# A change to a kernel

A Trainium2 kernel in raw Bass. Each change is traced through the code before it is run; then its result is given, and at the end why.

## The inputs

From the reference program:

~~~python
kernel_name = 'mk_hybrid_d1_jaxref_r8_c68f3c'
~~~

The reference program's inputs, by name, type and shape:

~~~text
L0_attn_a_x: float32 [4, 512, 128]
L0_attn_a_norm_w: float32 [2, 128]
L0_attn_a_in_proj_w: float32 [2, 512, 128]
L0_attn_a_conv_w: float32 [2, 256, 4]
L0_attn_a_conv_b: float32 [2, 256]
L0_attn_a_x_proj_w: float32 [2, 40, 256]
L0_attn_a_dt_w: float32 [2, 256, 8]
L0_attn_a_dt_b: float32 [2, 256]
L0_attn_a_A_log: float32 [2, 256, 16]
L0_attn_a_Dp: float32 [2, 256]
L0_attn_a_out_w: float32 [2, 128, 256]
L0_attn_b_Wq: float32 [128, 64]
L0_attn_b_Wk: float32 [128, 64]
L0_attn_b_Wg1: float32 [128, 16]
L0_attn_b_Wg2: float32 [16, 64]
L0_attn_b_Wv: float32 [128, 128]
L0_attn_b_Wg: float32 [128, 128]
L0_attn_b_bg: float32 [128]
L0_attn_b_Wo: float32 [128, 128]
L0_ffn_gate_w: float32 [8, 128]
L0_ffn_w1: float32 [8, 128, 512]
L0_ffn_b1: float32 [8, 512]
L0_ffn_w2: float32 [8, 512, 128]
L0_ffn_b2: float32 [8, 128]
~~~

## The kernel

This version passes the check below. Parts that the changes do not touch are left out, as marked.

~~~python
from contextlib import ExitStack
import numpy as np
import concourse.bass as bass
from concourse import mybir
P = 128
D = 128
B, SEQ = 4, 512
TOK = B * SEQ
NCH = 4
CH = TOK // NCH
LAYERS = 2
HALVES = 2
NST = 16
DTR = 8
KCONV = 4
BETA = 0.6
QTOK = 1024
SPAN = 64
UNITS = TOK // SPAN
UPB = SEQ // SPAN
GRP = 4
EXP, DFF, CAP = 8, 512, 320
SLOTS = EXP * CAP
NBLK = TOK // P
ST = SLOTS // P
GS = 4
NT = 3
FJ = DFF // P
HEADS, DK, DV = 16, 4, 8
GT = HEADS * DK * DV // P
EPS = 1e-5
FAR = 4096.0
# ... lines 33 to 35 left out
ALU = mybir.AluOpType
ACT = mybir.ActivationFunctionType
AX = mybir.AxisListType
SM = {}
# ... lines 40 to 45 left out
SMALL = _at
C_ID, C_AVG, C_AVG8, C_TRI, C_ONE, C_RAMP, C_EBASE, C_MASK, C_IOTA, C_CENTRE = range(10)
NCONST = 10
XW = 3 * 2 * NST + DTR
GQ, GK, GV, GG, GO, GG1, GEND = 0, 512, 1024, 1536, 1664, 1792, 1808
NORMS = [(True, None), (False, 0), (False, 1), (True, None), (True, None)]
def pieces(e):
    a = e * CAP
    out = []
    while a < (e + 1) * CAP:
        n = min(P - a % P, (e + 1) * CAP - a)
        out.append((a // P, a % P, n, a - e * CAP))
        a += n
    return out
def centred_before(k):
    return sum(c for c, _ in NORMS[:k])
def build(nc, io):
    with ExitStack() as ctx:
        def sb(name, shape, dt=F32):
            return ctx.enter_context(nc.sbuf_tensor(name, shape, dt))
        sems = {}
        def sem(name):
            if name not in sems:
                sems[name] = ctx.enter_context(nc.semaphore(name))
            return sems[name]
        X = sb("X", [P, TOK])
        F = sb("F", [P, 8 * TOK])
        BIG = sb("BIG", [P, 12 * TOK])
        STK = sb("STK", [P, TOK], BF16)
        SEL = sb("SEL", [P, NST, P], BF16)
        AUX = sb("AUX", [P, TOK])
        WIN = sb("WIN", [P, LAYERS, 4 * P])
        XPW = sb("XPW", [P, LAYERS, HALVES, XW])
        DTW = sb("DTW", [P, LAYERS, HALVES * P])
        WOUT = sb("WOUT", [P, LAYERS, HALVES, P])
        SMT = sb("SMT", [P, SMALL])
        CST = sb("CST", [P, NCONST, P])
        NEGA = sb("NEGA", [P, LAYERS * HALVES, NST])
        RTS = sb("RTS", [P, 9, NBLK])
        IDX = sb("IDX", [P, ST], U32)
        A0 = sb("A0", [P, HALVES * NST * (UNITS + 1)])
        PS = ctx.enter_context(nc.psum_tensor("PS", [P, 8, CH], F32))
        ident = CST[:, C_ID, :]
        avg_all = CST[:, C_AVG, :]
        W1 = BIG[:, 0:2 * TOK].rearrange("p (e f) -> p e f", e=EXP)
        W2 = BIG[:, 2 * TOK:4 * TOK].rearrange("p (e j d) -> p e j d", e=EXP, j=FJ)
        RT = AUX[:, 0:10 * P].rearrange("p (i d) -> p i d", d=P)
        def tile(k):
            return BIG[:, (4 + k) * TOK:(5 + k) * TOK]
        XN = tile(7)
        def small(name, k=0):
            return SMT[:, SM[name] + k:SM[name] + k + 1]
        def ch(ap, c):
            return ap[:, c * CH:(c + 1) * CH]
        def flat(ap):
            return ap.rearrange("p a b -> p (a b)")
        xs = F[:, 0:2 * TOK].rearrange("p (m t) -> p m t", m=HALVES)
        zs = F[:, 2 * TOK:4 * TOK].rearrange("p (m t) -> p m t", m=HALVES)
        delta = F[:, 4 * TOK:6 * TOK].rearrange("p (m t) -> p m t", m=HALVES)
        u = F[:, 6 * TOK:8 * TOK].rearrange("p (m t) -> p m t", m=HALVES)
        Y = u
        def slot(par, k):
            return BIG[:, (9 * par + k) * 1024:(9 * par + k + 1) * 1024].rearrange("p (m t) -> p m t", m=HALVES)
        def xpad(par):
            return BIG[:, (9 * par + 7) * 1024:(9 * par + 7) * 1024 + HALVES * (SEQ + 3)].rearrange(
                "p (m t) -> p m t", m=HALVES)
        def split_rest(par):
            return slot(par, 6)[0:96, 0, :]
        def split_mid(par):
            return slot(par, 5)[0:96, 0, :].bitcast(BF16)[:, 0:CH]
        def rank(par):
            return slot(par, 6)[:, 1, :]
        dec = [BIG[:, g * 8192:(g + 1) * 8192].rearrange("p (m j n t) -> p m j n t", m=HALVES, j=GRP, n=NST) for g in (0, 1)]
        state = BIG[:, 16384:18432].rearrange("p (m n t) -> p m n t", m=HALVES, n=NST)
        prod = [BIG[:, 18432 + k * 2048:20480 + k * 2048].rearrange("p (m n t) -> p m n t", m=HALVES, n=NST) for k in (0, 1)]
        rbm = [BIG[0:SPAN + NST, 22528 + k * 1024:23552 + k * 1024] for k in (0, 1)]
        ut = [AUX[0:SPAN + NST, k * 256:(k + 1) * 256] for k in (0, 1)]
        us = [AUX[:, 512 + k * 128:640 + k * 128].rearrange("p (m t) -> p m t", m=HALVES) for k in (0, 1)]
        bt = AUX[0:SPAN, 768:768 + UNITS * NST].rearrange("p (i n) -> p i n", n=NST)
        carry = AUX[:, 1280:1312].rearrange("p (m n) -> p m n", m=HALVES)
        zero_w = AUX[0:SPAN + NST, 1312:1328]
        one_e = BIG[:, 9216:13312].rearrange("p (m t) -> p m t", m=HALVES)
        above = BIG[:, 18432:22528].rearrange("p (m t) -> p m t", m=HALVES)
        a0 = A0[:, :].rearrange("p (m n i) -> p m n i", m=HALVES, n=NST)
        rows_in = F[:, 0:SLOTS].rearrange("p (k d) -> p k d", d=P)
        rows_out = F[:, 3072:3072 + SLOTS].rearrange("p (k d) -> p k d", d=P)
        xdisp = F[:, 6144:6144 + SLOTS]
        hid = [F[:, 8704 + k * FJ * CAP:8704 + (k + 1) * FJ * CAP].rearrange("p (j s) -> p j s", j=FJ) for k in (0, 1)]
        xtok = F[:, 11264:11264 + TOK].rearrange("p (k d) -> p k d", d=P)
        fetched = F[:, 13312:13312 + TOK].rearrange("p (k d) -> p k d", d=P)
        diag = tile(3).rearrange("p (k d) -> p k d", d=P)
        row_hot = tile(0)[:, 0:TOK // 2].bitcast(BF16).rearrange("p (k d) -> p k d", d=P)
        passed = RT[:, 0:3, :].rearrange("p a b -> p (a b)")[:, 0:NBLK * (ST + 1)].rearrange("p (b h) -> p b h", h=ST + 1)
        tile_hot = RT[:, 3:6, :].rearrange("p a b -> p (a b)")[:, 0:NBLK * ST].bitcast(BF16).rearrange(
            "p (b i h) -> p b i h", i=2, h=ST)
# ... lines 141 to 144 left out
        GC = F[:, 8192:8192 + 2 * GT * P + HEADS * DK]
        GW = F[:, 9472:9472 + GEND]
        RED = GC[:, 0:GT * P].rearrange("p (g m) -> p g m", g=GT)
        SPR = GC[:, GT * P:2 * GT * P].rearrange("p (g m) -> p g m", g=GT)
        WG2 = GC[:, 2 * GT * P:2 * GT * P + HEADS * DK]
        token_dram = [nc.dram_tensor(f"tokens{k}", (TOK, D), F32, kind="Internal").ap() for k in (0, 1)]
        result_dram = [nc.dram_tensor(f"results{k}", (TOK, D), F32, kind="Internal").ap() for k in (0, 1)]
        def norm_input(k, c):
            if k == 0:
                return [(sem("x_loaded"), 16)]
            if k == 1:
                return [(sem("norm_out"), c + 1)]
            if k == 2:
                return [(sem("outproj_added"), c + 1)]
            if k == 3:
                return [(sem("moe_added"), c + 1)]
            return [(sem("o_copied"), c // 2 + 1)]
        def norm_buffers(k):
            src = tile(6) if k == 4 else X[:, :]
            dst = X[:, :] if k == 0 else (tile(6) if k == 4 else XN[:, :])
            t = {1: 4, 2: 0}.get(k, 3)
            return src, dst, tile(t), tile(t + 1), tile(t + 2)
        def norm_pe(pe, k):
            src, _, _, sq, _ = norm_buffers(k)
            avg = CST[:, C_AVG8, :] if k == 4 else avg_all
            if NORMS[k][0]:
                for c in range(NCH):
                    for s, v in norm_input(k, c):
                        pe.wait_ge(s, v)
                    pe.matmul(PS[:, c, :], avg, ch(src, c), start=True, stop=True).then_inc(sem("mean_ps"), 1)
            for c in range(NCH):
                pe.wait_ge(sem("squared"), NCH * k + c + 1)
                pe.matmul(PS[:, 4 + c, :], avg, ch(sq, c), start=True, stop=True).then_inc(sem("var_ps"), 1)
# ... lines 178 to 209 left out
        def rows_until(k, h):
            return NT * EXP * k + sum(1 for e in range(EXP) for tl, _, _, _ in pieces(e) if tl <= h)
        def norm_done(k, c=NCH - 1):
            return NCH * k + c + 1
        eps_tile = sb("EPSC", [P, 2])
        eps_col = eps_tile[:, 0:1]
        block = ctx.enter_context(nc.Block())
        @block.sync
        def _(sp):
# ... lines 219 to 221 left out
            sp.dma_start(WIN[:, :, :], io["w_in"]).then_inc(sem("mamba_loaded"), 16)
            sp.dma_start(XPW[:, :, :, :], io["w_x"]).then_inc(sem("mamba_loaded"), 16)
            sp.dma_start(DTW[96:96 + DTR + 1, :, :], io["w_dt"]).then_inc(sem("mamba_loaded"), 16)
            sp.dma_start(WOUT[:, :, :, :], io["w_out"]).then_inc(sem("mamba_loaded"), 16)
# ... lines 226 to 240 left out
            for k in (0, 1):
                for c in range(NCH):
                    sp.wait_ge(sem("token_rows"), NBLK * k + 4 * (c + 1))
                    sp.dma_start(token_dram[k][c * CH:(c + 1) * CH, :].rearrange("(j p) d -> p j d", p=P),
                                 xtok[:, 4 * c:4 * c + 4, :]).then_inc(sem("tokens_stored"), 16)
                sp.wait_ge(sem("scattered"), 16 * ST * (k + 1))
# ... lines 247 to 253 left out
            for c in range(NCH):
                sp.wait_ge(sem("moe_added"), NCH + c + 1)
                sp.dma_start(io["out"][:, c * CH:(c + 1) * CH], ch(X[:, :], c)).then_inc(sem("out_stored"), 16)
            sp.wait_ge(sem("tokens_stored"), 16 * NCH * 2)
            sp.wait_ge(sem("results_zeroed"), 32)
# ... lines 259 to 261 left out
        def _(pool):
# ... lines 263 to 266 left out
            for L in range(LAYERS):
# ... lines 268 to 271 left out
                for par in (0, 1):
                    nc.gpsimd.memset(xpad(par)[:, :, 0:KCONV - 1], 0.0).then_inc(sem("pads_set"), 1)
                    pool.wait_ge(sem("pads_set"), 4 * L + 2 * par + 1)
                    nc.gpsimd.memset(rank(par)[96:P, :], 1.0).then_inc(sem("pads_set"), 1)
                    pool.wait_ge(sem("pads_set"), 4 * L + 2 * par + 2)
                if L == 0:
                    nc.gpsimd.memset(zero_w, 0.0).then_inc(sem("zero_set"), 1)
                def split(c):
                    q = NCH * L + c
                    pool.wait_ge(sem("split_rest"), q + 1)
                    rest, mid = split_rest(c % 2), split_mid(c % 2)
                    part = slice(c * CH, (c + 1) * CH)
                    nc.gpsimd.tensor_copy(mid, rest).then_inc(sem("split_mid"), 1)
                    pool.wait_ge(sem("split_mid"), q + 1)
                    nc.gpsimd.tensor_copy(STK[32:64, part], mid[32:64, :]).then_inc(sem("split_done"), 1)
                    pool.wait_ge(sem("split_done"), 2 * q + 1)
                    nc.gpsimd.tensor_tensor(STK[64:96, part], rest[64:96, :], mid[64:96, :], ALU.subtract).then_inc(sem("split_done"), 1)
                    pool.wait_ge(sem("split_done"), 2 * q + 2)
                def sp_rest(c):
                    part = slice(c * CH, (c + 1) * CH)
                    pool.wait_ge(sem("sp_low"), NCH * L + c + 1)
                    pool.wait_ge(sem("sp_max"), NCH * L + c + 1)
                    nc.gpsimd.tensor_tensor(above[:, :, part], above[:, :, part], delta[:, :, part], ALU.subtract).then_inc(sem("sp_rest"), 1)
                for c in range(NCH - 1):
# ... lines 296 to 301 left out
                def inputs_of(s, base):
                    if not (isinstance(base, int) and base + s < 2):
                        pool.wait_ge(sem("ut_ps"), U0 + base + s - 1)
                    at = (base + s) * SPAN
                    sl = slice(at, at + SPAN) if isinstance(at, int) else bass.ds(at, SPAN)
                    nc.gpsimd.tensor_tensor(us[s % 2], delta[:, :, sl], xs[:, :, sl], ALU.mult).then_inc(sem("us_ready"), 1)
                def rows_of_b(s, base):
                    if not (isinstance(base, int) and base + s < 2):
                        pool.wait_ge(sem("v1_ps"), U0 + base + s - 1)
                        pool.wait_ge(sem("ut_ps"), U0 + base + s)
                    row = bt[:, base + s, :] if isinstance(base, int) else bt[:, bass.ds(base + s, 1), :].rearrange("p a n -> p (a n)")
                    nc.gpsimd.tensor_tensor(rbm[s % 2][0:SPAN, :].rearrange("p (n t) -> p n t", n=NST),
                                            CST[0:SPAN, C_MASK, 0:SPAN].unsqueeze(1).to_broadcast([SPAN, NST, SPAN]),
                                            row.unsqueeze(2).to_broadcast([SPAN, NST, SPAN]),
                                            ALU.mult).then_inc(sem("rb_ready"), 1)
                def fold(s, base):
                    p = prod[s % 2]
                    pool.wait_ge(sem("readout"), U0 + base + s + 1)
                    for h in (8, 4):
                        nc.gpsimd.tensor_tensor(p[:, :, 0:h, :], p[:, :, 0:h, :], p[:, :, h:2 * h, :], ALU.add
                                                ).then_inc(sem("folded"), 1)
                        if h == 8:
                            pool.wait_ge(sem("folded"), 2 * (U0 + base + s) + 1)
                def pool_slot(s, base, more=True):
                    if more:
                        inputs_of(s + 2, base)
                        rows_of_b(s + 2, base)
                    if not (isinstance(base, int) and base + s == 0):
                        fold(s - 1, base)
# ... lines 331 to 339 left out
                with pool.Fori(0, B - 1) as b:
                    for s in range(2, UPB + 2):
                        pool_slot(s, UPB * b)
                for s in range(2, UPB):
                    pool_slot(s, UNITS - UPB, s + 2 < UPB)
                fold(UPB - 1, UNITS - UPB)
            for k in (0, 1):
                if k == 0:
# ... lines 348 to 367 left out
        def _(act):
            chain = [0]
            def link(ins):
                chain[0] += 1
                ins.then_inc(sem("act_chain"), 1)
                act.wait_ge(sem("act_chain"), chain[0])
# ... lines 374 to 378 left out
            for L in range(LAYERS):
                norm_act(act, 1 + L)
                act.wait_ge(sem("pads_set"), 4 * (L + 1))
                if L == 0:
                    act.wait_ge(sem("results_zeroed"), 32)
                    act.wait_ge(sem("sel_ready"), 1)
                def inner_out(c):
                    q = NCH * L + c
                    for m in range(HALVES):
                        act.wait_ge(sem("inner_ps"), HALVES * q + m + 1)
                        if c >= 2:
                            act.wait_ge(sem("conv_done"), q - 1)
                        nc.scalar.activation(xpad(c % 2)[:, m, KCONV - 1:], PS[:, m, :], ACT.Copy).then_inc(sem("xb_out"), 1)
                def gate_out(c):
                    for m in range(HALVES):
                        act.wait_ge(sem("z_ps"), HALVES * (NCH * L + c) + m + 1)
                        nc.scalar.activation(ch(zs[:, m, :], c), PS[:, HALVES + m, :], ACT.Silu).then_inc(sem("z_out"), 1)
                def conv_out(c):
                    act.wait_ge(sem("conv_done"), NCH * L + c + 1)
                    nc.scalar.activation(xs[:, :, c * CH:(c + 1) * CH], slot(c % 2, 0), ACT.Silu).then_inc(sem("xs_ready"), 1)
                def small_out(c):
                    q = NCH * L + c
                    act.wait_ge(sem("xproj_ps"), q + 1)
                    nc.scalar.activation(rank(c % 2)[96:96 + DTR, :], PS[96:96 + DTR, 4, :], ACT.Copy).then_inc(sem("rank_ready"), 1)
                    act.wait_ge(sem("bt_ps"), q + 1)
                    nc.scalar.activation(flat(bt[:, UPB * c:UPB * (c + 1), :]), PS[0:SPAN, 5, 0:UPB * NST], ACT.Copy
                                         ).then_inc(sem("bt_ready"), 1)
                def sp_abs(c):
                    act.wait_ge(sem("dt_ps"), NCH * L + c + 1)
                    nc.scalar.activation(delta[:, :, c * CH:(c + 1) * CH], PS[:, 6:8, :], ACT.Abs).then_inc(sem("sp_abs"), 1)
                def sp_max(c):
                    nc.scalar.activation(above[:, :, c * CH:(c + 1) * CH], PS[:, 6:8, :], ACT.Relu).then_inc(sem("sp_max"), 1)
                def sp_exp(c):
                    part = slice(c * CH, (c + 1) * CH)
                    act.wait_ge(sem("sp_abs"), NCH * L + c + 1)
                    nc.scalar.activation(delta[:, :, part], delta[:, :, part], ACT.Exp, scale=-1.0).then_inc(sem("sp_e"), 1)
                def skip_out(c):
                    act.wait_ge(sem("xs_ready"), NCH * L + c + 1)
                    for m in range(HALVES):
                        nc.scalar.activation(Y[:, m, c * CH:(c + 1) * CH], xs[:, m, c * CH:(c + 1) * CH], ACT.Copy,
                                             scale=small("dp", HALVES * L + m)).then_inc(sem("dx_ready"), 1)
                for c in range(NCH):
                    inner_out(c)
                    gate_out(c)
                    if c > 0:
                        small_out(c - 1)
                        sp_abs(c - 1)
                        sp_max(c - 1)
                        skip_out(c - 1)
                    conv_out(c)
                for c in range(NCH - 1):
                    sp_exp(c)
                small_out(NCH - 1)
                sp_abs(NCH - 1)
                sp_exp(NCH - 1)
                for c in range(NCH):
                    part = slice(c * CH, (c + 1) * CH)
                    act.wait_ge(sem("sp_u"), NCH * L + c + 1)
                    act.wait_ge(sem("sp_low"), NCH * L + c + 1)
                    nc.scalar.activation(one_e[:, :, part], one_e[:, :, part], ACT.Ln).then_inc(sem("sp_log"), 1)
                act.wait_ge(sem("dec_zeroed"), 2 * L + 1)
                act.wait_ge(sem("delta_ready"), NCH * L + 1)
                U0 = L * UNITS
                def decays(gpar, part, tok0):
                    for j in range(8):
                        m, n = divmod(8 * part + j, NST)
                        sl = slice(tok0, tok0 + GRP * SPAN) if isinstance(tok0, int) else bass.ds(tok0, GRP * SPAN)
                        ins = nc.scalar.activation(
                            dec[gpar][:, m, :, n, 1:SPAN],
                            delta[:, m, sl].rearrange("p (j t) -> p j t", j=GRP)[:, :, 1:SPAN],
                            ACT.Exp, scale=NEGA[:, HALVES * L + m, n:n + 1])
                    if part == GRP - 1:
                        ins.then_inc(sem("decays_ready"), 1)
                def act_slot(s, base, group=True, turned=True):
                    if turned:
                        act.wait_ge(sem("ut_ps"), U0 + base + s + 3)
                        act.wait_ge(sem("v1_ps"), U0 + base + s + 1)
                        nc.scalar.activation(ut[s % 2], PS[0:SPAN + NST, 6, 0:256], ACT.Copy).then_inc(sem("ut_out"), 1)
                    if group:
                        g = s // GRP + 1
                        if s % GRP == 0 and not (isinstance(base, int) and base + s < GRP):
                            act.wait_ge(sem("state1"), U0 + base + s)
                        decays(g % 2, s % GRP, base * SPAN + g * GRP * SPAN)
                for part in range(GRP):
                    decays(0, part, 0)
                    if part == 0:
                        sp_max(NCH - 1)
                        skip_out(NCH - 1)
                    if part < 2:
                        act.wait_ge(sem("ut_ps"), U0 + part + 1)
                        nc.scalar.activation(ut[part], PS[0:SPAN + NST, 6, 0:256], ACT.Copy).then_inc(sem("ut_out"), 1)
                    if part == 2:
                        act.wait_ge(sem("dec_zeroed"), 2 * L + 2)
                        act.wait_ge(sem("a0_arg"), L + 1)
                        nc.scalar.activation(a0[:, :, :, 0:UNITS], a0[:, :, :, 0:UNITS], ACT.Exp).then_inc(sem("a0_exp"), 1)
                act_slot(0, 0)
                act_slot(1, 0)
                with act.Fori(0, B - 1) as b:
                    for s in range(2, UPB + 2):
                        act_slot(s, UPB * b)
                for s in range(2, UPB):
                    act_slot(s, UNITS - UPB, s < GRP, s + 2 < UPB)
            def moe(k):
                for c in range(NCH):
                    act.wait_ge(sem("centred_ps"), NCH * k + c + 1)
                    nc.scalar.activation(ch(sq_moe, c), PS[:, c, :], ACT.Square).then_inc(sem("moe_squared"), 1)
                act.wait_ge(sem("token_var_ps"), k + 1)
                nc.scalar.activation(RTS[:, 8, :], PS[:, 1, 256:256 + NBLK], ACT.Sqrt, bias=eps_col).then_inc(sem("token_std"), 1)
                act.wait_ge(sem("token_rstd"), k + 1)
                for t in range(NBLK):
                    act.wait_ge(sem("rows_ps"), NCH * k + t // 4 + 1)
                    nc.scalar.activation(xtok[:, t, :], PS[:, 4 + t // 4, t % 4 * P:(t % 4 + 1) * P], ACT.Copy,
                                         scale=RTS[:, 8, t:t + 1]).then_inc(sem("token_rows"), 1)
                act.wait_ge(sem("shifted"), k + 1)
# ... lines 493 to 503 left out
            act.wait_ge(sem("rank16_ps"), 2)
            nc.scalar.activation(tile(5)[0:16, 0:QTOK], flat(PS[0:16, 0:2, :]), ACT.Copy).then_inc(sem("rank16"), 1)
            act.wait_ge(sem("kg_ps"), NCH)
            gates = tile(0)[:, 0:QTOK]
# ... lines 508 to 510 left out
            def copy_o(th):
                act.wait_ge(sem("o_part"), GT * (th + 1))
                nc.scalar.activation(tile(6)[:, th * QTOK:(th + 1) * QTOK], flat(PS[:, 6:8, :]), ACT.Copy
                                     ).then_inc(sem("o_copied"), 1)
            def copy_v(i):
                act.wait_ge(sem("v_ps"), i + 1)
                if i >= 2:
                    act.wait_ge(sem("kv_done"), i - 1)
                nc.scalar.activation(zs[:, 0, (i % 2) * QTOK:(i % 2 + 1) * QTOK], flat(PS[:, 2:4, :]), ACT.Copy
                                     ).then_inc(sem("v_out"), 1)
            copy_v(0)
# ... lines 522 to 524 left out
            for c in range(NCH):
                act.wait_ge(sem("gate_ps"), c + 1)
                nc.scalar.activation(ch(xs[:, 0, :], c), PS[:, 6 + c % 2, :], ACT.Silu, bias=small("bg")).then_inc(sem("gate_out"), 1)
            for i in range(2 * GT):
                if i >= 2:
# ... lines 530 to 536 left out
        def _(dve):
            chain = [0]
            def link(ins):
                chain[0] += 1
                ins.then_inc(sem("dve_chain"), 1)
                dve.wait_ge(sem("dve_chain"), chain[0])
# ... lines 543 to 546 left out
            for L in range(LAYERS):
                norm_dve(dve, 1 + L)
                def sp_low(c):
                    q = NCH * L + c
                    part = slice(c * CH, (c + 1) * CH)
                    dve.wait_ge(sem("sp_e"), q + 1)
                    nc.vector.tensor_scalar(one_e[:, :, part], delta[:, :, part], 1.0, None, ALU.add).then_inc(sem("sp_u"), 1)
                    dve.wait_ge(sem("sp_u"), q + 1)
                    nc.vector.scalar_tensor_tensor(out=delta[:, :, part], in0=one_e[:, :, part], scalar=-1.0, in1=delta[:, :, part],
                                                   op0=ALU.add, op1=ALU.subtract).then_inc(sem("sp_low"), 1)
                for c in range(NCH + 1):
# ... lines 558 to 565 left out
                    if c < NCH:
                        q = NCH * L + c
                        dve.wait_ge(sem("pads_set"), 4 * (L + 1))
                        if c >= 2:
                            dve.wait_ge(sem("xs_ready"), q - 1)
                        for j in range(KCONV):
                            for m in range(HALVES):
                                if j == 0:
                                    dve.wait_ge(sem("xb_out"), HALVES * q + m + 1)
                                tap = xpad(c % 2)[:, m, j:j + SEQ]
                                acc = slot(c % 2, 0)[:, m, :]
                                w = small("conv_w", KCONV * (HALVES * L + m) + j)
                                if j == 0:
                                    ins = nc.vector.tensor_scalar(acc, tap, w, small("conv_b", HALVES * L + m), ALU.mult, ALU.add)
                                else:
                                    ins = nc.vector.scalar_tensor_tensor(out=acc, in0=tap, scalar=w, in1=acc, op0=ALU.mult, op1=ALU.add)
                                if j < KCONV - 1:
                                    taps[0] += 1
                                    ins.then_inc(sem("taps"), 1)
                            if j < KCONV - 1:
                                dve.wait_ge(sem("taps"), taps[0])
                        ins.then_inc(sem("conv_done"), 1)
                    if c > 0:
                        q = NCH * L + c - 1
                        part = slice((c - 1) * CH, c * CH)
                        dve.wait_ge(sem("xproj_ps"), q + 1)
                        bc = PS[0:96, 4, :]
                        if c >= 3:
                            dve.wait_ge(sem("split_done"), 2 * (q - 1))
                        link(nc.vector.tensor_copy(STK[0:96, part], bc))
                        nc.vector.tensor_tensor(split_rest((c - 1) % 2), bc, STK[0:96, part], ALU.subtract).then_inc(sem("split_rest"), 1)
                sp_low(NCH - 1)
                for c in range(NCH):
                    q = NCH * L + c
                    part = slice(c * CH, (c + 1) * CH)
                    dve.wait_ge(sem("sp_log"), q + 1)
                    dve.wait_ge(sem("sp_rest"), q + 1)
                    nc.vector.tensor_tensor(delta[:, :, part], one_e[:, :, part], above[:, :, part], ALU.add).then_inc(sem("delta_ready"), 1)
                dve.wait_ge(sem("delta_ready"), NCH * (L + 1))
                nc.vector.memset(BIG[:, 8192:16384].rearrange("p (s t) -> p s t", t=SPAN)[:, :, 0:1], 0.0).then_inc(sem("dec_zeroed"), 1)
                for m in range(HALVES):
                    ins = nc.vector.tensor_tensor(
                        a0[:, m, :, 0:UNITS],
                        delta[:, m, :].rearrange("p (i t) -> p i t", t=SPAN)[:, :, 0].unsqueeze(1).to_broadcast([P, NST, UNITS]),
                        NEGA[:, HALVES * L + m, :].unsqueeze(2).to_broadcast([P, NST, UNITS]), ALU.mult)
                ins.then_inc(sem("a0_arg"), 1)
                dve.wait_ge(sem("a0_exp"), L + 1)
                nc.vector.memset(a0[:, :, :, 0:UNITS + 1:UPB], 0.0).then_inc(sem("a0_ready"), 1)
                dve.wait_ge(sem("a0_ready"), L + 1)
                U0 = L * UNITS
                def dve_slot(s, base, groups):
                    par = s % 2
                    if s % GRP == 0 or (isinstance(base, int) and base + s == 0):
                        dve.wait_ge(sem("decays_ready"), (U0 + s) // GRP + 1 + groups)
# ... lines 620 to 632 left out
                    if not (isinstance(base, int) and base + s < 2):
                        dve.wait_ge(sem("y_ps"), U0 + base + s - 1)
                    nc.vector.tensor_tensor(prod[par].rearrange("p m n t -> p m (n t)"), state.rearrange("p m n t -> p m (n t)"),
                                            flat(PS[:, 4:6, :]).unsqueeze(1).to_broadcast([P, HALVES, NST * SPAN]),
                                            ALU.mult).then_inc(sem("readout"), 1)
                    if not (isinstance(base, int) and base + s < 2):
                        gate(s - 2, base)
                def gate(s, base):
                    dve.wait_ge(sem("y_ps"), U0 + base + s + 1)
                    at = (base + s) * SPAN
                    sl = slice(at, at + SPAN) if isinstance(at, int) else bass.ds(at, SPAN)
                    nc.vector.tensor_tensor(Y[:, :, sl], PS[:, 7, 0:2 * SPAN].rearrange("p (m t) -> p m t", m=HALVES), zs[:, :, sl],
                                            ALU.mult).then_inc(sem("gated"), 1)
                dve_slot(0, 0, 0)
                dve_slot(1, 0, 0)
                with dve.Fori(0, B - 1) as b:
                    for s in range(2, UPB + 2):
                        dve_slot(s, UPB * b, UPB // GRP * b)
                for s in range(2, UPB):
                    dve_slot(s, UNITS - UPB, (UNITS - UPB) // GRP)
                def add_projected(c):
                    dve.wait_ge(sem("outproj_ps"), NCH * L + c + 1)
                    nc.vector.tensor_tensor(ch(X[:, :], c), ch(X[:, :], c), PS[:, c, :], ALU.add).then_inc(sem("outproj_added"), 1)
                add_projected(0)
                gate(UPB - 2, UNITS - UPB)
                add_projected(1)
                add_projected(2)
                gate(UPB - 1, UNITS - UPB)
                add_projected(3)
            dve.wait_ge(sem("x_again"), 16)
# ... lines 663 to 665 left out
            def by_block(ap):
                return ap.rearrange("p (b e) -> p b e", e=EXP)
            def over(ap):
                return ap.unsqueeze(2).to_broadcast([P, NBLK, EXP])
            def moe(k):
                for c in range(NCH):
                    dve.wait_ge(sem("moe_squared"), NCH * k + c + 1)
                    nc.vector.tensor_copy(ch(centred, c), PS[:, c, :]).then_inc(sem("moe_centred"), 1)
                R = [RT[:, i, :] for i in range(10)]
                S = [RTS[:, i, :] for i in range(8)]
# ... lines 676 to 725 left out
                for t in range(NBLK):
                    nc.vector.tensor_scalar(diag[:, t, :], ident, S[7][:, t:t + 1], None, ALU.mult).then_inc(sem("diagonals"), 1)
                def turned(g):
                    dve.wait_ge(sem("disp_ps"), ST // GS * k + g + 1)
                    nc.vector.tensor_copy(xdisp[:, g * CH:(g + 1) * CH], PS[:, g % 2, :]).then_inc(sem("dispatched"), 1)
                turned(0)
                turned(1)
# ... lines 733 to 739 left out
            def made(k, e):
                if k == 0 and e == 0:
                    dve.wait_ge(sem("b2_loaded"), 16)
                dve.wait_ge(sem("rows2_ps"), EXP * k + e + 1)
                for i, (h, a, n, _) in enumerate(pieces(e)):
                    nc.vector.tensor_tensor(rows_out[a:a + n, h, :], PS[a:a + n, 6 + e % 2, i * P:(i + 1) * P],
                                            B2R[a:a + n, e, :], ALU.add).then_inc(sem("rows_made"), 1)
# ... lines 747 to 775 left out
            for c in range(NCH):
                nc.vector.tensor_tensor(ch(xs[:, 1, :], c), ch(tile(6), c), ch(xs[:, 0, :], c), ALU.mult).then_inc(sem("o_gated"), 1)
            for c in range(NCH):
                dve.wait_ge(sem("attn_ps"), c + 1)
                nc.vector.tensor_tensor(ch(X[:, :], c), ch(X[:, :], c), PS[:, c, :], ALU.add).then_inc(sem("attn_added"), 1)
            moe(1)
        @block.tensor
        def _(pe):
            def mm(out, lhsT, rhs, start=True, stop=True):
                return nc.tensor.matmul(out, lhsT, rhs, start=start, stop=stop)
            pe.wait_ge(sem("consts_loaded"), 16)
            norm_pe(pe, 0)
            for L in range(LAYERS):
                norm_pe(pe, 1 + L)
                if L == 0:
                    pe.wait_ge(sem("mamba_loaded"), 64)
                def in_proj(c, part):
                    q = NCH * L + c
                    pe.wait_ge(sem("norm_out"), norm_done(1 + L, c))
                    for m in range(HALVES):
                        if c > 0:
                            pe.wait_ge(sem("z_out" if part else "xb_out"), HALVES * (q - 1) + m + 1)
                        k = HALVES * part + m
                        mm(PS[:, k, :], WIN[:, L, k * P:(k + 1) * P], ch(XN, c)).then_inc(sem("z_ps" if part else "inner_ps"), 1)
                def x_proj(c):
                    q = NCH * L + c
                    part = slice(c * CH, (c + 1) * CH)
                    pe.wait_ge(sem("xs_ready"), q + 1)
                    if c:
                        pe.wait_ge(sem("rank_ready"), q)
                        pe.wait_ge(sem("split_rest"), q)
                        pe.wait_ge(sem("bt_ready"), q)
                    for m in range(HALVES):
                        ins = mm(PS[0:XW, 4, :], XPW[:, L, m, :], xs[:, m, part], m == 0, m == HALVES - 1)
                    ins.then_inc(sem("xproj_ps"), 1)
                    for k in range(UPB):
                        at = c * CH + k * SPAN
                        for m in range(HALVES):
                            ins = mm(PS[0:SPAN, 5, k * NST:(k + 1) * NST], xs[:, m, at:at + SPAN], XPW[:, L, m, 0:NST],
                                     m == 0, m == HALVES - 1)
                    ins.then_inc(sem("bt_ps"), 1)
                def dt_proj(c):
                    q = NCH * L + c
                    pe.wait_ge(sem("rank_ready"), q + 1)
                    if c:
                        pe.wait_ge(sem("sp_abs"), q)
                        pe.wait_ge(sem("sp_max"), q)
                    for m in range(HALVES):
                        ins = mm(PS[:, 6 + m, :], DTW[96:96 + DTR + 1, L, m * P:(m + 1) * P], rank(c % 2)[96:96 + DTR + 1, :])
                    ins.then_inc(sem("dt_ps"), 1)
                in_proj(0, 0)
                in_proj(0, 1)
                for c in range(NCH):
                    if c + 1 < NCH:
                        in_proj(c + 1, 0)
                        in_proj(c + 1, 1)
                    x_proj(c)
                    dt_proj(c)
                pe.wait_ge(sem("split_done"), 2 * NCH * (L + 1))
                pe.wait_ge(sem("sel_ready"), 1)
                pe.wait_ge(sem("zero_set"), 1)
                pe.wait_ge(sem("sp_abs"), NCH * (L + 1))
                pe.wait_ge(sem("sp_max"), NCH * (L + 1))
                pe.wait_ge(sem("dx_ready"), HALVES * NCH * (L + 1))
                pe.wait_ge(sem("momentum_rows"), 32 * (L + 1))
                U0 = L * UNITS
                def turn(s, base):
                    par = s % 2
                    pe.wait_ge(sem("us_ready"), U0 + base + s + 1)
                    if not (isinstance(base, int) and base + s == 0):
                        pe.wait_ge(sem("ut_out"), U0 + base + s)
                    if s % UPB == 0:
                        mm(PS[SPAN:SPAN + NST, 6, 0:256], zero_w, flat(CST[0:SPAN + NST, 0:2, :]))
                    else:
                        pe.wait_ge(sem("rb_ready"), U0 + base + s)
                        mm(PS[SPAN:SPAN + NST, 6, 0:256], rbm[1 - par].rearrange("p (n t) -> p n t", n=NST)[:, :, SPAN - 1],
                           ut[1 - par])
                    for m in range(HALVES):
                        ins = nc.tensor.transpose(PS[0:SPAN, 6, m * P:(m + 1) * P], us[par][:, m, :], ident)
                    ins.then_inc(sem("ut_ps"), 1)
                def sum_y(s, base):
                    pe.wait_ge(sem("folded"), 2 * (U0 + base + s) + 2)
                    if not (isinstance(base, int) and base + s == 0):
                        pe.wait_ge(sem("gated"), U0 + base + s)
                    at = (base + s) * SPAN
                    sl = slice(at, at + SPAN) if isinstance(at, int) else bass.ds(at, SPAN)
                    mm(PS[:, 7, 0:2 * SPAN], ident, Y[:, :, sl], True, False)
                    for n in range(4):
                        ins = mm(PS[:, 7, 0:2 * SPAN], ident, prod[s % 2][:, :, n, :], False, n == 3)
                    ins.then_inc(sem("y_ps"), 1)
                def out_proj(c):
                    pe.wait_ge(sem("gated"), U0 + UPB * (c + 1))
                    for m in range(HALVES):
                        ins = mm(PS[:, c, :], WOUT[:, L, m, :], Y[:, m, c * CH:(c + 1) * CH], m == 0, m == HALVES - 1)
                    ins.then_inc(sem("outproj_ps"), 1)
                def pe_slot(s, base, turned=True):
                    par = s % 2
                    first = isinstance(base, int) and base + s == 0
                    pe.wait_ge(sem("ut_out"), U0 + base + s + 1)
                    pe.wait_ge(sem("rb_ready"), U0 + base + s + 1)
                    for m in range(HALVES):
                        if not first:
                            pe.wait_ge(sem(f"state{m}"), U0 + base + s)
                        for j in range(2):
                            nc.tensor.matmul(PS[:, 2 * m + j, :], ut[par][:, m * P:(m + 1) * P],
                                             rbm[par][:, j * CH:(j + 1) * CH], start=True, stop=False, skip_group_check=True)
                    pe.wait_ge(sem("carried"), U0 + L + base + s + 1)
                    for m in range(HALVES):
                        for j in range(2):
                            ins = nc.tensor.matmul(PS[:, 2 * m + j, :].rearrange("p (n t) -> p n t", t=SPAN)[:, :, 0], ident,
                                                   carry[:, m, 8 * j:8 * j + 8], start=False, stop=True, skip_group_check=True)
                        ins.then_inc(sem(f"v{m}_ps"), 1)
                    if not first:
                        pe.wait_ge(sem("readout"), U0 + base + s)
                    at = (base + s) * SPAN
                    sl = slice(at, at + SPAN) if isinstance(at, int) else bass.ds(at, SPAN)
                    for n in range(NST):
                        ins = mm(PS[:, 4 + n // 8, (n % 8) * SPAN:(n % 8 + 1) * SPAN], SEL[0:96, n, :], STK[0:96, sl])
                    ins.then_inc(sem("c_ps"), 1)
                    if not (isinstance(base, int) and base + s < 2):
# ... lines 896 to 902 left out
                with pe.Fori(0, B - 1) as b:
                    for s in range(2, UPB + 2):
                        pe_slot(s, UPB * b)
                for s in range(2, UPB):
                    pe_slot(s, UNITS - UPB, s + 2 < UPB)
                pe.wait_ge(sem("state1"), U0 + UNITS)
                out_proj(0)
                sum_y(UPB - 2, UNITS - UPB)
                out_proj(1)
                out_proj(2)
                sum_y(UPB - 1, UNITS - UPB)
                out_proj(3)
            def moe(k):
                for c in range(NCH):
                    pe.wait_ge(sem("stream_added" if k == 0 else "attn_added"), c + 1)
                    mm(PS[:, c, :], CST[:, C_CENTRE, :], ch(X[:, :], c)).then_inc(sem("centred_ps"), 1)
                pe.wait_ge(sem("moe_centred"), NCH * (k + 1))
                for t in range(NBLK):
                    ins = mm(PS[:, 1, 256 + t:257 + t], sq_moe[:, t * P:(t + 1) * P], CST[:, C_AVG, 0:1])
                ins.then_inc(sem("token_var_ps"), 1)
                for t in range(NBLK):
                    ins = mm(PS[:, 0, EXP * t:EXP * (t + 1)], centred[:, t * P:(t + 1) * P],
                             SMT[:, SM["gate"]:SM["gate"] + EXP])
                ins.then_inc(sem("logits_ps"), 1)
                for c in range(NCH):
                    for t in range(4):
                        ins = nc.tensor.transpose(PS[:, 4 + c, t * P:(t + 1) * P],
                                                  centred[:, (4 * c + t) * P:(4 * c + t + 1) * P], ident)
                    ins.then_inc(sem("rows_ps"), 1)
                pe.wait_ge(sem("chosen"), k + 1)
                mm(PS[:, 1, 0:P], CST[:, C_TRI, :], RT[:, 3, :])
                mm(PS[:, 2, 0:P], CST[:, C_ONE, :], RT[:, 3, :]).then_inc(sem("counts_ps"), 1)
                for t in range(NBLK):
                    pe.wait_ge(sem("row_hot"), NBLK * k + t + 1)
                    ins = mm(PS[:, 3, 0:2 * ST], row_hot[:, t, :], tile_hot[:, t].rearrange("p i h -> p (i h)"),
                             t == 0, t == NBLK - 1)
                ins.then_inc(sem("index_ps"), 1)
# ... lines 940 to 943 left out
                def turn_rows(g):
                    pe.wait_ge(sem(f"gathered{g}"), 16 * GS * (k + 1))
                    if g >= 2:
                        pe.wait_ge(sem("dispatched"), ST // GS * k + g - 1)
                    for i in range(GS):
                        ins = nc.tensor.transpose(PS[:, g % 2, i * P:(i + 1) * P], rows_in[:, GS * g + i, :], ident)
                    ins.then_inc(sem("disp_ps"), 1)
                def first_layer(e):
                    pe.wait_ge(sem("dispatched"), ST // GS * k + ((e + 1) * CAP + CH - 1) // CH)
                    for j in range(FJ):
                        if e:
                            pe.wait_ge(sem("hidden"), FJ * (EXP * k + e - 1) + j + 1)
                        mm(PS[:, 2 + j, 0:CAP], W1[:, e, j * P:(j + 1) * P], xdisp[:, e * CAP:(e + 1) * CAP]
                           ).then_inc(sem("hid_ps"), 1)
                def second_layer(e):
                    pe.wait_ge(sem("hidden"), FJ * (EXP * k + e + 1))
                    if e >= 2:
                        pe.wait_ge(sem("rows_made"), NT * (EXP * k + e - 1))
                    for i, (_, a, n, s0) in enumerate(pieces(e)):
                        for j in range(FJ):
                            ins = mm(PS[a:a + n, 6 + e % 2, i * P:(i + 1) * P], hid[e % 2][:, j, s0:s0 + n], W2[:, e, j, :],
                                     j == 0, j == FJ - 1)
                    ins.then_inc(sem("rows2_ps"), 1)
# ... lines 967 to 984 left out
            for c in range(NCH):
                pe.wait_ge(sem("norm_out"), norm_done(3, c))
                mm(PS[0:16, c, :], GW[:, GG1:GG1 + 16], ch(XN[:, :], c)).then_inc(sem("rank16_ps"), 1)
            pe.wait_ge(sem("norm_out"), norm_done(3))
            def gate(c):
                mm(PS[:, 6 + c % 2, :], GW[:, GG:GG + P], ch(XN[:, :], c)).then_inc(sem("gate_ps"), 1)
            gate(0)
            gate(1)
            pe.wait_ge(sem("rank16"), 2)
            kr = HEADS * DK
            for c in range(NCH):
                mm(PS[c // 2 * kr:(c // 2 + 1) * kr, 4 + c % 2, :], WG2[0:16, :], ch(tile(5)[0:16, :], c)).then_inc(sem("kg_ps"), 1)
            def part(i, bank, w0):
                th, g = divmod(i, GT)
                for j in range(2):
                    a = th * QTOK + j * CH
                    ins = mm(PS[:, bank + j, :], GW[:, w0 + g * P:w0 + (g + 1) * P], XN[:, a:a + CH])
                return ins
            def values(i):
                if i:
                    pe.wait_ge(sem("v_out"), i)
                part(i, 2, GV).then_inc(sem("v_ps"), 1)
            def keys(i):
                if i:
                    pe.wait_ge(sem("qs_done"), i)
                part(i, 0, GK).then_inc(sem("k_ps"), 1)
            def decay(i):
                th, g = divmod(i, GT)
                if i:
                    pe.wait_ge(sem("gla_state"), i)
                for j in range(2):
                    ins = mm(PS[:, 4 + j, :], SPR[th * kr:(th + 1) * kr, g, :],
                             tile(0)[th * kr:(th + 1) * kr, j * CH:(j + 1) * CH])
                ins.then_inc(sem("decay_ps"), 1)
            def read_out(i):
                th, g = divmod(i, GT)
                pe.wait_ge(sem("qs_done"), i + 1)
                if i == GT:
                    pe.wait_ge(sem("o_copied"), 1)
                for j in range(2):
                    ins = nc.tensor.matmul(PS[:, 6 + j, :], RED[:, g, :],
                                           tile(2)[:, (i % 2) * QTOK + j * CH:(i % 2) * QTOK + (j + 1) * CH],
                                           start=g == 0, stop=g == GT - 1)
                ins.then_inc(sem("o_part"), 1)
# ... lines 1029 to 1047 left out
            for c in range(NCH):
                pe.wait_ge(sem("o_gated"), c + 1)
                mm(PS[:, c, :], GW[:, GO:GO + P], ch(xs[:, 1, :], c)).then_inc(sem("attn_ps"), 1)
            moe(1)
_SHAPES = {
# ... lines 1053 to 1083 left out
def kernel(**inputs):
# ... lines 1085 to 1088 left out
    at = {k[len("L0_attn_b_"):]: v for k, v in a.items() if k.startswith("L0_attn_b_")}
    ff = {k[len("L0_ffn_"):]: v for k, v in a.items() if k.startswith("L0_ffn_")}
    consts, sel, momentum, red, spr = _constants()
    def halves(v):
        v = v.reshape(LAYERS, HALVES, P, -1)
        return v.transpose(2, 0, 1, 3).reshape(P, -1)
# ... lines 1095 to 1123 left out
    for name, shape in _SHAPES.items():
        host[f"in_{name}"] = np.ascontiguousarray(arrays[name])
        assert host[f"in_{name}"].shape == shape, (name, host[f"in_{name}"].shape, shape)
        io[name] = nc.dram_tensor(f"in_{name}", shape, F32, kind="ExternalInput").ap()
    io["out"] = nc.dram_tensor("out_x", (P, TOK), F32, kind="ExternalOutput").ap()
# ... lines 1129 to 1132 left out
~~~

## The check

Each version is built for the chip and then run in the instruction-level simulator with its race detector on. The run must end, and the outputs must be finite and agree with the reference within bounds. A version can fail by a data race, a semaphore race, a deadlock, NaN or inf, wrong values, a read of memory that it has not written, or a refusal by the build. The simulator fills memory that was never written with NaN and refuses most reads of bytes that still belong to an earlier tile.

## Change 1, to the kernel above

~~~diff
--- before.py
+++ after.py
@@ -113,6 +113,8 @@
             return slot(par, 6)[0:96, 0, :]
         def split_mid(par):
             return slot(par, 5)[0:96, 0, :].bitcast(BF16)[:, 0:CH]
+        def b_rows(par):
+            return slot(par, 5)[0:NST, 1, :]
         def rank(par):
             return slot(par, 6)[:, 1, :]
         dec = [BIG[:, g * 8192:(g + 1) * 8192].rearrange("p (m j n t) -> p m j n t", m=HALVES, j=GRP, n=NST) for g in (0, 1)]
@@ -400,6 +402,9 @@
                     q = NCH * L + c
                     act.wait_ge(sem("xproj_ps"), q + 1)
                     nc.scalar.activation(rank(c % 2)[96:96 + DTR, :], PS[96:96 + DTR, 4, :], ACT.Copy).then_inc(sem("rank_ready"), 1)
+                    nc.scalar.activation(b_rows(c % 2), PS[0:NST, 4, :], ACT.Copy).then_inc(sem("b_rows"), 1)
+                def bt_out(c):
+                    q = NCH * L + c
                     act.wait_ge(sem("bt_ps"), q + 1)
                     nc.scalar.activation(flat(bt[:, UPB * c:UPB * (c + 1), :]), PS[0:SPAN, 5, 0:UPB * NST], ACT.Copy
                                          ).then_inc(sem("bt_ready"), 1)
@@ -424,6 +429,7 @@
                         small_out(c - 1)
                         sp_abs(c - 1)
                         sp_max(c - 1)
+                        bt_out(c - 1)
                         skip_out(c - 1)
                     conv_out(c)
                 for c in range(NCH - 1):
@@ -431,11 +437,14 @@
                 small_out(NCH - 1)
                 sp_abs(NCH - 1)
                 sp_exp(NCH - 1)
+                bt_out(NCH - 1)
                 for c in range(NCH):
                     part = slice(c * CH, (c + 1) * CH)
                     act.wait_ge(sem("sp_u"), NCH * L + c + 1)
                     act.wait_ge(sem("sp_low"), NCH * L + c + 1)
                     nc.scalar.activation(one_e[:, :, part], one_e[:, :, part], ACT.Ln).then_inc(sem("sp_log"), 1)
+                    if c == 0:
+                        sp_max(NCH - 1)
                 act.wait_ge(sem("dec_zeroed"), 2 * L + 1)
                 act.wait_ge(sem("delta_ready"), NCH * L + 1)
                 U0 = L * UNITS
@@ -462,7 +471,6 @@
                 for part in range(GRP):
                     decays(0, part, 0)
                     if part == 0:
-                        sp_max(NCH - 1)
                         skip_out(NCH - 1)
                     if part < 2:
                         act.wait_ge(sem("ut_ps"), U0 + part + 1)
@@ -808,12 +816,6 @@
                     for m in range(HALVES):
                         ins = mm(PS[0:XW, 4, :], XPW[:, L, m, :], xs[:, m, part], m == 0, m == HALVES - 1)
                     ins.then_inc(sem("xproj_ps"), 1)
-                    for k in range(UPB):
-                        at = c * CH + k * SPAN
-                        for m in range(HALVES):
-                            ins = mm(PS[0:SPAN, 5, k * NST:(k + 1) * NST], xs[:, m, at:at + SPAN], XPW[:, L, m, 0:NST],
-                                     m == 0, m == HALVES - 1)
-                    ins.then_inc(sem("bt_ps"), 1)
                 def dt_proj(c):
                     q = NCH * L + c
                     pe.wait_ge(sem("rank_ready"), q + 1)
@@ -823,6 +825,11 @@
                     for m in range(HALVES):
                         ins = mm(PS[:, 6 + m, :], DTW[96:96 + DTR + 1, L, m * P:(m + 1) * P], rank(c % 2)[96:96 + DTR + 1, :])
                     ins.then_inc(sem("dt_ps"), 1)
+                    pe.wait_ge(sem("b_rows"), q + 1)
+                    for k in range(UPB):
+                        ins = nc.tensor.transpose(PS[0:SPAN, 5, k * NST:(k + 1) * NST], b_rows(c % 2)[:, k * SPAN:(k + 1) * SPAN],
+                                                  ident[0:NST, 0:NST])
+                    ins.then_inc(sem("bt_ps"), 1)
                 in_proj(0, 0)
                 in_proj(0, 1)
                 for c in range(NCH):
~~~

### Trace

**Step 1. The diff, hunk by hunk.**
- H1 adds `b_rows(par)` = `slot(par, 5)[0:NST, 1, :]`: 16 partitions of 512 fp32 in BIG.
- H2 makes `small_out` copy `PS[0:NST, 4, :]` to `b_rows` with new semaphore `b_rows`. The bank 5 copy becomes `bt_out`.
- H3 calls `bt_out(c - 1)` after `sp_max(c - 1)`.
- H4 calls `bt_out(NCH - 1)` after `sp_exp(NCH - 1)`, and `sp_max(NCH - 1)` after the first Ln.
- H5 removes `sp_max(NCH - 1)` from the first decay part.
- H6 removes the 16 matmuls into bank 5 from `x_proj`.
- H7 adds a wait on `b_rows` and 8 transposes into bank 5 to `dt_proj`, which now raises `bt_ps`.

**Step 2. Where does `b_rows` lie?** `slot(0, 5)` is BIG columns 5120 to 6144, so `b_rows(0)` is 5632 to 6144. `slot(1, 5)` is 14336 to 15360, so `b_rows(1)` is 14848 to 15360. `split_mid` is the m = 0 half bitcast to BF16 with 512 elements, which is 256 fp32 columns: 5120 to 5376 and 14336 to 14592. `rank` is in slot 6. `one_e` ends at 13312 and `above` starts at 18432. The printed chunk-phase buffers do not meet it.

**Step 3. Values and shapes of the transposes.** The old product used `XPW[:, L, m, 0:NST]` as its moving operand, giving tokens on partitions and 16 columns. Rows 0 to 15 of `PS[0:XW, 4, :]` come from the same weight columns as stationary operand, so they hold the same numbers with tokens along the free dimension. Transposing `[16, 64]` against `ident[0:NST, 0:NST]` gives `[64, 16]` at `PS[0:SPAN, 5, k*16:(k+1)*16]`. All operands are fp32, both inputs start at partition 0, and the eight outputs fill 128 columns of one bank. The values agree.

**Step 4. Written before read?** For q = 0, ACT writes `b_rows(0)` and raises `b_rows` to 1; PE waits `sem("b_rows"), q + 1` = 1. At q = 5 in the second layer both sides use 6, and at q = 7 both use 8. Every count has one increment per chunk from one engine.

**Step 5. Can a buffer be overwritten early?** `b_rows(0)` is rewritten at c = 2. ACT has by then passed `bt_out(0)`, which waits `bt_ps` at 1, after the transposes of chunk 0. At c = 3, `bt_out(1)` has closed the read of `b_rows(1)`. Bank 5 is rewritten by `dt_proj(c)`, and `x_proj(c)` earlier waited `sem("bt_ready"), q`. Bank 4 is rewritten by `x_proj(c)` after `dt_proj(c - 1)` waited for the new ACT read. These orders hold.

**Step 6. Does the early zeroing of the decay buffers meet `b_rows`?** The memset of BIG 8192:16384 hits column 14848. DVE reaches it after waiting `sp_log` at q + 1 for the last chunk, and ACT issues that Ln only after `bt_out(NCH - 1)` has waited `bt_ps`. That memset is closed. The other zeroing, of dec[0], is in left-out lines and is not judged.

**Step 7. Does the longer circle between PE and ACT close on itself?** First trip: PE issues `in_proj(0)`, `in_proj(1)` as ACT frees banks, then `x_proj(0)`, `dt_proj(0)`. ACT at c = 1 runs `inner_out(1)`, `gate_out(1)`, `small_out(0)`, `sp_abs(0)`, `sp_max(0)`, `bt_out(0)`. The wait on `dt_ps` at 1 needs only `rank_ready`; `bt_ps` needs `b_rows`, issued before it. PE then meets `in_proj(2)`, which needs `xb_out` and `z_out` of chunk 1, already issued. `x_proj(1)` needs `bt_ready` at 1, supplied by `bt_out(0)`. The last trip needs `sp_abs` and `sp_max` of chunk 2 for `dt_proj(3)`, both issued in ACT's trip 3. No cycle appears.

**Step 8. The moved `sp_max(NCH - 1)`.** It reads banks 6 and 7 after `sp_abs(3)` waited `dt_ps`. PE's next writes there follow `sem("sp_max"), NCH * (L + 1)`. Its output is chunk 3 of `above`, columns 19968 to 20480 and 22016 to 22528, disjoint from the other chunks. GpSimd subtracts only after `sem("sp_max")`. The Ln before it needs `sp_low(0)`, which does not depend on chunk 3's maximum. The move holds.

**Step 9. Who else reads bank 4?** After `xproj_ps` reaches q + 1, DVE runs `bc = PS[0:96, 4, :]`, `tensor_copy(STK[0:96, part], bc)` and the subtraction that also reads `bc`. Before the change ACT read only `PS[96:96 + DTR, 4, :]`. Partitions 96 to 103 are quadrant 3 and DVE's 0 to 95 are quadrants 0, 1 and 2. The new copy reads `PS[0:NST, 4, :]`, which is quadrant 0 of the same bank.

**Step 10. Does anything order the two?** ACT waits `sem("xproj_ps"), q + 1`, copies rank, then copies `b_rows`. DVE waits the same semaphore value. For q = 0, both can start on value 1. DVE waits on neither `b_rows` nor `rank_ready` there, and ACT waits on neither `split_rest` nor `dve_chain` before the copy. In the middle trip `x_proj(2)` waits for both readers of chunk 1, which orders only PE's next write. In the last chunk ACT reaches `small_out(3)` after `sp_exp(2)`, while DVE reaches its copy after the c = 4 prologue, partly unseen; the printed lines give no order either.

**Step 11. Are two reads harmless?** The Trainium skill's PSUM page says ScalarE and VectorE on one bank and one 32-partition quadrant at once raise a collision, reads against reads included, and colliding readers mostly get wrong data. Different quadrants run clean, which is what the old split at partition 96 relied on. In the MoE, DVE's copy of `PS[:, c, :]` waits for `moe_squared`, so that pair is serialised; the new pair has no such line.

**Step 12. Weighing.** Addresses, values, counts and progress trace clean. The remaining fault is the unordered access of ACT and DVE to bank 4, quadrant 0, possible from the first chunk. Both are reads, so the bytes themselves do not race; the forecast rests on the bank rule being checked. A data race of the bank-conflict kind is expected, with a pass as the alternative if read pairs are not reported.

Verdict before the run: it fails with a data race (chance of passing: 36 in 100).

### Result

The version failed with a data race.

~~~text
PsumBankConflict: PSUM bank conflict (core 0): DVE READ(PS) and the earlier Activation READ(PS) both use PSUM bank 4, partitions 0-31, and nothing orders them: the earlier instruction is Activation instruction #36 and engine DVE is only synchronized with Activation instructions through #32.
Prior Instruction I-1334 : ACT Activation out=[dt.float32@BIG_set+5632:[[24576, 16], [1, 512]]] in=[dt.float32@PS_set+2048:[[4096, 16], [1, 512]], 0, 1, 0] func=ActivationFunctionType.Copy  update:S[b_rows]++1
Current Instruction I-2411 : DVE TensorCopy wait:S[xproj_ps]>=1 out=[dt.bfloat16@STK_set:[[2048, 96], [1, 512]]] in=[dt.float32@PS_set+2048:[[4096, 96], [1, 512]]]  update:S[dve_chain]++1
~~~

## Trying a fix

Steps 9 to 11 found this fault. ACT #36 is the `b_rows` copy and DVE's `TensorCopy` into `STK` is the reader with `S[xproj_ps]>=1`, both in bank 4, partitions 0-31. DVE needs a wait for `b_rows` at `q + 1` before both of its reads.

~~~diff
--- before.py
+++ after.py
@@ -598,4 +598,5 @@
                         part = slice((c - 1) * CH, c * CH)
                         dve.wait_ge(sem("xproj_ps"), q + 1)
+                        dve.wait_ge(sem("b_rows"), q + 1)
                         bc = PS[0:96, 4, :]
                         if c >= 3:
~~~

ACT's copy now completes before either DVE read of the chunk, and the next `x_proj` still waits for both readers. `small_out` needs only `xproj_ps`, and the ACT calls before it need no later DVE work, so no circle is visible. One `b_rows` increment per chunk matches `q + 1` in both layers. The remaining risk is the left-out zeroing of `dec[0]`, which could meet PE's late read of `b_rows(0)` at column 5632. Chance of passing: 84 in 100.

The patched version passed the check.

The run confirms that one wait on `b_rows` removes the conflict in the simulator; the patched version was not run on a chip. The patch cures the fault and keeps the whole change. It gives up the overlap of DVE's bank 4 reads with ACT's `rank` and `b_rows` copies. The older wait on `xproj_ps` is now implied. The pass also shows no conflict at the zeroing of `dec[0]`, whose lines are left out.

## Why change 1 failed

The rule that decides is on the Trainium skill's PSUM page: two engines in one bank and one 32-partition quadrant at once collide, reads against reads included. Before the change ACT's read in this phase stayed in the fourth quadrant and DVE's in the first three, so the pair needed no wait. On a chip, overlapping reads raise an error status and mostly return wrong data.

The trace in hindsight. The forecast was right. Steps 9 and 10 decided it, and both hold. The result settles the doubt in step 12, whether read pairs are reported: they are.

Step 6 left the zeroing of `dec[0]` unjudged and step 10 met a partly unseen prologue; the run of the patched version shows no fault at either.

To carry over. When an engine gains a read of a PSUM bank, list every other engine's accesses to that bank by 32-partition quadrant, reads included, and find a wait that orders each pair sharing a quadrant.
